# A change to a kernel

A Trainium2 kernel in raw Bass. Each change is traced through the code before it is run; then its result is given, and at the end why.

## The inputs

From the reference program:

~~~python
kernel_name = 'mk_adaln_d1_jaxref_r2_e56152'
_drawn_inputs = setup_inputs
def setup_inputs(seed: int=0):
    np.random.seed(seed)
    _w = jnp.asarray
    def _L0_attn_setup():
        import jax, jax.numpy as jnp
        import numpy as np
        EPS = 1e-12
        key = jax.random.key(seed)
        k1, k2 = jax.random.split(key)
        b, n, d = (4, 2048, 512)
        x = jax.random.normal(k1, (b, n, d), dtype=jnp.float32)
        W_qkva = jax.random.normal(k2, (3 * d, d), dtype=jnp.float32) * 0.02
        gamma = jnp.ones((d,), dtype=jnp.float32)
        return {'x': x, 'W_qkva': W_qkva, 'gamma': gamma}
    _L0_attn_in = _L0_attn_setup()
    def _L0_ffn_setup():
        import jax, jax.numpy as jnp
        import numpy as np
        BLOCK = 16
        _GRID = jnp.array([0.0, 0.5, 1.0, 1.5, 2.0, 3.0, 4.0, 6.0], dtype=jnp.float32)
        _MID = jnp.array([0.25, 0.75, 1.25, 1.75, 2.5, 3.5, 5.0], dtype=jnp.float32)
        def fp4_quant_dequant(x):
            shape = x.shape
            xb = x.reshape(shape[:-1] + (shape[-1] // BLOCK, BLOCK))
            scale = jnp.max(jnp.abs(xb), axis=-1, keepdims=True) / 6.0
            scale = jnp.maximum(scale, jnp.float32(1e-12))
            xn = xb / scale
            idx = jnp.searchsorted(_MID, jnp.abs(xn))
            q = _GRID[idx] * jnp.sign(xn) * scale
            return q.reshape(shape)
        def fp4_linear(x, w):
            xq = fp4_quant_dequant(x)
            wq = fp4_quant_dequant(w)
            return jnp.einsum('bsk,nk->bsn', xq, wq)
        key = jax.random.key(seed)
        k1, k2, k3, k4 = jax.random.split(key, 4)
        H, I = (512, 1408)
        x = jax.random.normal(k1, (4, 2048, H), dtype=jnp.float32)
        w_gate = jax.random.normal(k2, (I, H), dtype=jnp.float32) * 0.02
        w_up = jax.random.normal(k3, (I, H), dtype=jnp.float32) * 0.02
        w_down = jax.random.normal(k4, (H, I), dtype=jnp.float32) * 0.02
        return {'x': x, 'w_gate': w_gate, 'w_up': w_up, 'w_down': w_down}
    _L0_ffn_in = _L0_ffn_setup()
    _L0_c = _w((lambda *s: np.random.randn(*s).astype(np.float32) * 0.05)(2, 512))
    _L0_wmod = _w((lambda *s: np.random.randn(*s).astype(np.float32) * 0.05)(512, 6 * 512) * 512 ** (-0.5))
    _d = {'L0_attn_x': _L0_attn_in['x'], 'L0_attn_W_qkva': _L0_attn_in['W_qkva'], 'L0_attn_gamma': _L0_attn_in['gamma'], 'L0_ffn_w_gate': _L0_ffn_in['w_gate'], 'L0_ffn_w_up': _L0_ffn_in['w_up'], 'L0_ffn_w_down': _L0_ffn_in['w_down'], 'L0_c': _L0_c, 'L0_wmod': _L0_wmod}
    _x0 = _d['L0_attn_x']
    _d['L0_attn_x'] = jax.random.normal(jax.random.fold_in(jax.random.key(seed), 1), (2, 4096, 512), dtype=_x0.dtype)
    del _x0
    return _d
def setup_inputs(seed=0):
    import zlib
    import numpy as np
    out = dict(_drawn_inputs(seed))
    spreads = {'L0_attn_gamma': (1.0, 0.6)}
    factors = {'L0_ffn_w_gate': 2.689}
    for name, (base, spread) in spreads.items():
        noise = np.random.default_rng([zlib.crc32(name.encode()), seed]).standard_normal(out[name].shape)
        drawn = base * np.exp(spread * noise) if base else spread * noise
        out[name] = jnp.asarray(drawn.astype(out[name].dtype))
    for name, factor in factors.items():
        out[name] = (out[name] * factor).astype(out[name].dtype)
    return out
~~~

## The kernel

This version passes the check below. Parts that the changes do not touch are left out, as marked.

~~~python
from contextlib import ExitStack
import concourse.bass as bass
from concourse import mybir
ALU = mybir.AluOpType
ACT = mybir.ActivationFunctionType
AX = mybir.AxisListType
F32 = mybir.dt.float32
F16 = mybir.dt.float16
I32 = mybir.dt.int32
P = 128
LN_EPS = 1e-5
NORM_EPS = 1e-12
# ... lines 13 to 21 left out
def adaln_block_kernel(nc, x, w_qkva, gamma, w_gate, w_up, w_down, c, w_mod, out):
    B, S, D = x.shape
    F = w_gate.shape[0]
    KD = D // P
    KF = F // P
# ... lines 27 to 29 left out
    NT = S // P
    CH = D // P
    NQ = 3 * CH
    CHUNKS = [(s, min(GT, F - s)) for s in range(0, F, GT)]
    NC = len(CHUNKS)
    NBX, NBF = D // BLOCK, F // BLOCK
    assert D == GT and F % P == 0 and NC == 3 and NG % 2 == 0 and NT % 2 == 0
    x1_dram = nc.dram_tensor("x1_scratch", (B, S, D), F32, kind="Internal").ap()
    x_group = x.rearrange("b (g j p) d -> (b g) p j d", p=P, j=NJ)
    x1_group = x1_dram.rearrange("b (g j p) d -> (b g) p j d", p=P, j=NJ)
    x1_tile = x1_dram.rearrange("b (t p) d -> (b t) p d", p=P)
    out_tile = out.rearrange("b (t p) d -> (b t) p d", p=P)
    with ExitStack() as ctx:
        def sb(name, shape, dt=F32):
            return ctx.enter_context(nc.sbuf_tensor(name, shape, dt))
        def sem(name):
            return ctx.enter_context(nc.semaphore(name))
        wq_hi, wq_lo = (sb(f"wq_{h}", [P, KD, 3 * D], F16) for h in ("hi", "lo"))
        wgu_hi, wgu_lo = (sb(f"wgu_{h}", [P, KD, 2 * F], F16) for h in ("hi", "lo"))
        wd_hi, wd_lo = (sb(f"wd_{h}", [P, KF, D], F16) for h in ("hi", "lo"))
        one_ca, sa, one_cb, sbb, gb = (sb(n, [P, B, D]) for n in ("one_ca", "sa", "one_cb", "sbb", "gb"))
        ident = sb("ident", [P, P])
# ... lines 52 to 60 left out
        def col(name, n=1):
            if name not in cols:
                cols[name] = (sum(k for _, k in cols.values()), n)
            at, n = cols[name]
            assert at + n <= 64
            return small[:, at:at + n]
# ... lines 67 to 72 left out
        bank = [ctx.enter_context(nc.psum_tensor(f"bank{n}", [P, 512], F32)) for n in range(8)]
        LEAD = 3
        def wait(eng, s, value):
            if not (isinstance(value, int) and value <= 0):
                eng.wait_ge(s, value)
        def groups(eng, body):
            for b in range(B):
                for g in range(LEAD):
                    body(b * NG + g, g % 2, b, g == 0, False)
                with eng.Fori(b * NG + LEAD, b * NG + NG - 1, 2) as i:
                    body(i, 1, b, False, False)
                    body(i + 1, 0, b, False, False)
                body(b * NG + NG - 1, 1, b, False, True)
        def tiles(eng, body):
# ... lines 87 to 99 stand in the diff
        ga_size = view(CH * B).rearrange("p (c b) -> p c b", b=B)
        c_loaded, wmod_loaded, wq_loaded = sem("c_loaded"), sem("wmod_loaded"), sem("wq_loaded")
        ident_zero, ident_ready = sem("ident_zero"), sem("ident_ready")
        silu_ready, c_wide_ready = sem("silu_ready"), sem("c_wide_ready")
        mod_ready, mod_copied = sem("mod_ready"), sem("mod_copied")
        vec_turned = sem("vec_turned")
# ... lines 106 to 109 left out
        ROWS = [(part, dst, add) for part, dst, add in
                ((1, one_ca, 1.0), (0, sa, 0.0), (4, one_cb, 1.0), (3, sbb, 0.0), (5, gb, 0.0))]
        MOD = [(b, *row) for row in ROWS for b in range(B)]
        NMOD = len(MOD)
        with nc.Block() as block:
            @block.sync
            def _(sp):
                sp.dma_start(vec_rows[0:B * KD, :], c.rearrange("b (k p) -> (b k) p", p=P)).then_inc(c_loaded, 16)
                sp.dma_start(vec_rows[B * KD:NV, :], gamma.rearrange("(k p) -> k p", p=P)).then_inc(c_loaded, 16)
                sp.dma_start(wq_nat, w_qkva.rearrange("(n p) k -> p n k", p=P)).then_inc(wq_loaded, 16)
                sp.dma_start(wmod, w_mod.rearrange("(k p) n -> p k n", p=P)).then_inc(wmod_loaded, 16)
            @block.gpsimd
            def _(pool):
                pool.memset(ident[:, :], 0.0).then_inc(ident_zero, 1)
# ... lines 124 to 127 left out
                pool.affine_select(out=ident[:, :], in_=ident[:, :], compare_op=ALU.not_equal, fill=1.0,
# ... lines 129 to 133 left out
            def _(act):
                act.wait_ge(vec_turned, 1)
                act.activation(silu_c[:, :, :].rearrange("p k b -> p b k"),
                               bank[3][:, 0:B * KD].rearrange("p (b k) -> p b k", b=B), ACT.Silu).then_inc(silu_ready, 1)
                act.wait_ge(silu_ready, 1)
                act.activation(c_wide, silu_c[:, :, :].unsqueeze(3).broadcast_to([P, KD, B, P]),
                               ACT.Copy).then_inc(c_wide_ready, 1)
                act.wait_ge(gamma_scaled, 1)
                for n in range(KD * 3):
                    k, part = n // 3, n % 3
                    act.wait_ge(wq_turned, n + 1)
                    act.activation(wq_hi[:, k, part * D:(part + 1) * D], bank[4 + n % 4][:, :], ACT.Copy,
                                   scale=col("gamma_q", KD)[:, k:k + 1]).then_inc(wq_hi_ready, 1)
            @block.tensor
            def _(pe):
                pe.wait_ge(ident_ready, 1)
                pe.wait_ge(c_loaded, 32)
                pe.transpose(bank[3][:, 0:NV], vec_rows[:, :], ident[0:NV, 0:NV]).then_inc(vec_turned, 1)
                pe.wait_ge(wq_loaded, 16)
                for n in range(KD * 3):
                    k, part = n // 3, n % 3
                    if n >= 4:
                        pe.wait_ge(wq_split, n - 3)
                    for m in range(CH):
                        last = pe.transpose(bank[4 + n % 4][:, m * P:(m + 1) * P],
                                            wq_nat[:, part * CH + m, k * P:(k + 1) * P], ident[:, :])
# ... lines 160 to 170 left out
                for m in range(CH):
                    for k in range(KD):
                        at = 2 * D + m * P
# ... lines 174 to 177 left out
            def _(dve):
                step = [0]
                def then(ins):
                    step[0] += 1
                    ins.then_inc(setup_step, 1)
                    dve.wait_ge(setup_step, step[0])
# ... lines 184 to 202 left out
                for n in range(KD * 3):
                    k, part = n // 3, n % 3
                    at = slice(part * D, (part + 1) * D)
                    dve.wait_ge(wq_hi_ready, n + 1)
                    dve.scalar_tensor_tensor(wq_lo[:, k, at], bank[4 + n % 4][:, :], col("gamma_q", KD)[:, k:k + 1],
                                             wq_hi[:, k, at], ALU.mult, ALU.subtract).then_inc(wq_split, 1)
                for n, (b, part, dst, add) in enumerate(MOD):
                    dve.wait_ge(mod_ready, n + 1)
                    dve.tensor_scalar(dst[:, b, :], bank[n % 3][:, :], add, None, ALU.add).then_inc(mod_copied, 1)
# ... lines 212 to 245 left out
        for n, (w, at, width) in enumerate(PIECES):
            if w < 2:
                t0, nt = at // D, width // D
                for k in range(KD):
                    dst = [half[:, k, w * F + t0 * P:w * F + (t0 + nt) * P] for half in (wgu_hi, wgu_lo)]
                    TURNS.append((n, dst, [at + t * D + k * P for t in range(nt)]))
            else:
                m = at // F
                for k0 in range(0, KF, 4):
                    nk = min(4, KF - k0)
                    dst = [half[:, k0:k0 + nk, m * P:(m + 1) * P] for half in (wd_hi, wd_lo)]
# ... lines 257 to 270 left out
        with nc.Block() as block:
# ... lines 272 to 296 left out
            def _(act):
                def hi(t):
                    act.wait_ge(w_turned, t + 1)
                    act.activation(TURNS[t][1][0], turn_out(t), ACT.Copy).then_inc(w_hi_ready, 1)
# ... lines 301 to 323 left out
            def _(dve):
# ... lines 325 to 329 left out
                step = [0]
                def then(ins):
                    step[0] += 1
                    ins.then_inc(wk_step, 1)
                    dve.wait_ge(wk_step, step[0])
# ... lines 335 to 350 left out
                for n, (w, at, width) in enumerate(PIECES):
# ... lines 352 to 357 left out
                    dve.tensor_reduce(s, blocks, AX.X, ALU.max, apply_absolute_value=True).then_inc(wamax_ready, 1)
# ... lines 359 to 410 left out
        with nc.Block() as block:
            @block.sync
            def _(sp):
                def load_x(i, p):
                    wait(sp, xhat_ready, NJ * (i - 1))
                    sp.dma_start(xs[p], x_group[i]).then_inc(xs_loaded[p], 16)
                load_x(0, 0)
                load_x(1, 1)
                def group(i, p, b, first, last):
                    if not (b == B - 1 and last):
                        if not (b == B - 1 and isinstance(i, int) and i + 2 >= NGA):
                            sp.wait_ge(xhat_ready, NJ * (i + 1))
                            sp.dma_start(xs[p], x_group[i + 2]).then_inc(xs_loaded[p], 16)
                    if not (b == 0 and first):
                        sp.wait_ge(x1_ready, NJ * i)
                        sp.dma_start(x1_group[i - 1], xr[1 - p]).then_inc(x1_stored[1 - p], 16)
                    if not (b == 0 and first):
                        wait(sp, x1_stored[p], 8 * (i - p))
                    sp.dma_start(xr[p], x_group[i]).then_inc(xr_loaded[p], 16)
# ... lines 430 to 438 left out
                sp.wait_ge(x1_ready, NJ * NGA)
                sp.dma_start(x1_group[NGA - 1], xr[1]).then_inc(x1_stored[1], 16)
                for p in range(2):
                    sp.wait_ge(x1_stored[p], 8 * NGA)
            @block.gpsimd
            def _(pool):
                def adaln(i, p, b):
                    pool.wait_ge(mv_ready, NJ * (i + 1))
                    pool.tensor_tensor(rstd[:, p, :], mv[:, p, :, 1], ln_eps[:, 0:NJ], ALU.add).then_inc(var_ready, 1)
                    pool.wait_ge(var_ready, i + 1)
                    pool.tensor_tensor(rstd[:, p, :], rstd[:, p, :], minus_half[:, 0:NJ], ALU.pow).then_inc(rstd_ready, 1)
                    pool.wait_ge(rstd_ready, i + 1)
                    pool.tensor_tensor(shift[:, p, :], mv[:, p, :, 0], rstd[:, p, :], ALU.mult).then_inc(mr_ready, 1)
                    pool.wait_ge(mr_ready, i + 1)
                    pool.tensor_tensor(shift[:, p, :], shift[:, p, :], minus_one[:, 0:NJ], ALU.mult).then_inc(shift_ready, 1)
                    for j in range(NJ):
                        pool.wait_ge(xhat_ready, NJ * i + j + 1)
                        pool.tensor_tensor(u[p][:, j, :], u[p][:, j, :], one_ca[:, b, :], ALU.mult).then_inc(ca_ready, 1)
                        pool.wait_ge(ca_ready, NJ * i + j + 1)
                        pool.tensor_tensor(u[p][:, j, :], u[p][:, j, :], sa[:, b, :], ALU.add).then_inc(h_ready, 1)
                    pool.wait_ge(ssq_ready, NJ * (i + 1))
                    pool.tensor_tensor(spare[:, 0:1], spare[:, 1:2], spare[:, 2:3], ALU.mult)
                    pool.tensor_scalar(rnorm[:, p, :], ssq[:, p, :], NORM_EPS ** 2, None, ALU.max).then_inc(ssq_kept, 1)
                    pool.wait_ge(ssq_kept, i + 1)
                    pool.tensor_tensor(rnorm[:, p, :], rnorm[:, p, :], minus_half[:, 0:NJ], ALU.pow).then_inc(pow_ready, 1)
                    pool.wait_ge(pow_ready, i + 1)
                    pool.tensor_tensor(spare[:, 0:1], spare[:, 1:2], spare[:, 2:3], ALU.mult)
                    pool.tensor_scalar(rnorm[:, p, :], rnorm[:, p, :], float(D) ** 0.5 * 2.0 ** U_BITS, None,
                                       ALU.mult).then_inc(rnorm_ready, 1)
# ... lines 468 to 473 left out
            def _(act):
                def apply(i, p):
                    act.wait_ge(shift_ready, i + 1)
                    wait(act, xs_loaded[p], 8 * (i - p) + 16)
                    wait(act, uT_turned, KD * (i - 1))
                    for j in range(NJ):
                        act.activation(u[p][:, j, :], xs[p][:, j, :], ACT.Identity, scale=rstd[:, p, j:j + 1],
                                       bias=shift[:, p, j:j + 1]).then_inc(xhat_ready, 1)
                def squares(i, p):
                    for j in range(NJ):
                        act.wait_ge(h_ready, NJ * i + j + 1)
                        wait(act, ssq_ready, NJ * i + j)
# ... lines 486 to 492 left out
                def hi(i, p):
                    for k in range(KD):
                        act.wait_ge(uT_turned, KD * i + k + 1)
                        if k == 0:
                            wait(act, q_ready, CH * (i - 1))
                        act.activation(uT_hi[p][:, k, :], t_bank[k % 2][:, :], ACT.Copy).then_inc(uT_hi_ready, 1)
                def decays(i, m):
                    act.wait_ge(a_ready, CH * i + m + 1)
                    wait(act, state_ready, CH * i + m - 1)
# ... lines 502 to 507 left out
                def group(i, p, b, first, last):
                    more = not (b == B - 1 and last)
# ... lines 510 to 523 left out
            def _(pe):
                def turn_u(i, p):
                    pe.wait_ge(u_ready, NJ * (i + 1))
                    for k in range(KD):
                        if k < 2:
                            wait(pe, x1_ready, NJ * (i - 2) + 3 + k)
                            wait(pe, uT_ready, KD * i - 1 + k)
# ... lines 531 to 536 left out
                def products(i, p, m):
                    if m == 0:
                        pe.wait_ge(uT_ready, KD * (i + 1))
                    wait(pe, mix_ready, CH * i + m - 1)
                    for part, dst, ready in ((2, a_bank, a_ready), (1, kv_bank, kv_ready), (0, q_bank, q_ready)):
                        at = slice(part * D + m * P, part * D + (m + 1) * P)
# ... lines 543 to 548 left out
                        last.then_inc(ready, 1)
# ... lines 550 to 575 left out
            def _(dve):
                def stats(i, p):
                    wait(dve, xs_loaded[p], 8 * (i - p) + 16)
                    wait(dve, shift_ready, i - 1)
                    for j in range(NJ):
                        dve.bn_stats(bn[:, p, j, :], xs[p][:, j, :]).then_inc(bn_ready, 1)
                def mean_var(i, p):
                    for j in range(NJ):
                        dve.bn_aggr(mv[:, p, j, :], bn[:, p, j, :]).then_inc(mv_ready, 1)
# ... lines 585 to 589 left out
                def mix(i, p, b, m, first):
                    dve.wait_ge(decay_ready, CH * i + m + 1)
                    dve.wait_ge(kv_ready, CH * i + m + 1)
                    dve.tensor_tensor_scan(state[m], decay[m % 2], kv_bank[m % 2][:, :],
                                           0.0 if first else state[m][:, GT - 1:GT],
# ... lines 595 to 597 left out
                    wait(dve, mix_turned, NJ * (i - 1))
                    dve.scalar_tensor_tensor(mixT[p][:, m, :], q_bank[m % 2][:, :], ga[:, m, b:b + 1], state[m],
                                             ALU.mult, ALU.mult).then_inc(mix_ready, 1)
                def add_x(i, p):
                    wait(dve, xr_loaded[p], 8 * (i - p) + 16)
# ... lines 603 to 606 left out
                stats(0, 0)
                dve.wait_ge(bn_ready, NJ)
                mean_var(0, 0)
                stats(1, 1)
                dve.wait_ge(bn_ready, 2 * NJ)
                mean_var(1, 1)
                lo(0, 0)
                def group(i, p, b, first, last, has_second=True):
                    mix(i, p, b, 0, first)
                    mix(i, p, b, 1, first)
                    if not (b == 0 and first):
                        add_x(i - 1, 1 - p)
                    mix(i, p, b, 2, first)
                    if not (b == B - 1 and last):
                        lo(i + 1, 1 - p)
                    if has_second:
                        stats(i + 2, p)
                    mix(i, p, b, 3, first)
                    if has_second:
                        mean_var(i + 2, p)
                for b in range(B):
                    end = b == B - 1
                    for g in range(LEAD):
                        group(b * NG + g, g % 2, b, g == 0, False)
                    with dve.Fori(b * NG + LEAD, b * NG + NG - 3, 2) as i:
# ... lines 632 to 638 left out
        xn_in = [view(D) for _ in range(2)]
        x_res = [view(D) for _ in range(2)]
        xn = [view(D) for _ in range(2)]
# ... lines 642 to 644 left out
        xT_hi = [view(D // 2).bitcast(F16).rearrange("p (k t) -> p k t", k=KD) for _ in range(2)]
        xT_lo = [view(D // 2).bitcast(F16).rearrange("p (k t) -> p k t", k=KD) for _ in range(2)]
        h = [view(F) for _ in range(2)]
        y_h, e_h = view(F), view(F)
        s_h = [view(NBF) for _ in range(2)]
        r_h, sn_h = view(NBF), [view(NBF) for _ in range(2)]
        hT_hi = [view(F // 2).bitcast(F16).rearrange("p (k t) -> p k t", k=KF) for _ in range(2)]
        hT_lo = [view(F // 2).bitcast(F16).rearrange("p (k t) -> p k t", k=KF) for _ in range(2)]
        gated = [view(D) for _ in range(2)]
        fst = sb("fst", [P, 2, 16])
        BN, MEAN, VAR, RSTD, MR, SMAX, TWO_P, PH, DSC, HK = (slice(0, 6), slice(6, 7), slice(7, 8), slice(8, 9),
# ... lines 656 to 662 stand in the diff
        r_loaded = [sem(f"r_loaded{p}") for p in range(2)]
        o_stored = [sem(f"o_stored{p}") for p in range(2)]
        names = ("fbn fmv fvar frstd fmr fshift fxhat fcb fh xamax xs_ xr_ xz xy xe xt xn_ xsn xq xturn xhi xlo "
                 "gate up silu hid hamax hs hr hsmax htwo hp hz hy he ht hn hk hsn hq dsc hturn hhi hlo down gat fout")
        F_ = {n: sem("f_" + n) for n in names.split()}
        with nc.Block() as block:
            @block.sync
# ... lines 670 to 692 stand in the diff
                    sp.wait_ge(o_stored[p], 8 * NTA)
            @block.gpsimd
            def _(pool):
                def adaln(i, p, b):
                    st = fst[:, p, :]
                    pool.wait_ge(F_["fmv"], i + 1)
                    pool.tensor_tensor(st[:, RSTD], st[:, VAR], ln_eps[:, 0:1], ALU.add).then_inc(F_["fvar"], 1)
                    pool.wait_ge(F_["fvar"], i + 1)
                    pool.tensor_tensor(st[:, RSTD], st[:, RSTD], minus_half[:, 0:1], ALU.pow).then_inc(F_["frstd"], 1)
                    pool.wait_ge(F_["frstd"], i + 1)
                    pool.tensor_tensor(st[:, MR], st[:, MEAN], st[:, RSTD], ALU.mult).then_inc(F_["fmr"], 1)
                    pool.wait_ge(F_["fmr"], i + 1)
                    pool.tensor_tensor(st[:, MR], st[:, MR], minus_one[:, 0:1], ALU.mult).then_inc(F_["fshift"], 1)
                    pool.wait_ge(F_["fxhat"], i + 1)
                    pool.tensor_tensor(xn[p], xn[p], one_cb[:, b, :], ALU.mult).then_inc(F_["fcb"], 1)
                    pool.wait_ge(F_["fcb"], i + 1)
                    pool.tensor_tensor(xn[p], xn[p], sbb[:, b, :], ALU.add).then_inc(F_["fh"], 1)
                def xq(i, p, b):
                    pool.wait_ge(F_["xs_"], i + 1)
                    pool.tensor_tensor(sn_x[p], s_x[p], col("x_minus_k", B)[:, b:b + 1].broadcast_to([P, NBX]),
                                       ALU.mult).then_inc(F_["xsn"], 1)
                    pool.wait_ge(F_["xsn"], i + 1)
                    pool.wait_ge(F_["xn_"], i + 1)
                    pool.tensor_tensor(xn[p].rearrange("p (b k) -> p b k", k=BLOCK),
                                       e_x.rearrange("p (b k) -> p b k", k=BLOCK),
                                       sn_x[p].unsqueeze(2).broadcast_to([P, NBX, BLOCK]), ALU.mult).then_inc(F_["xq"], 1)
                def h_scales(i, p):
                    pool.wait_ge(F_["htwo"], i + 1)
                    wait(pool, F_["hq"], i - 1)
                    pool.tensor_tensor(fst[:, p, HK], fst[:, p, TWO_P], h_minus[:, 0:1], ALU.mult).then_inc(F_["hk"], 1)
                    pool.wait_ge(F_["hk"], i + 1)
                    pool.tensor_tensor(sn_h[p], s_h[p], fst[:, p, HK].broadcast_to([P, NBF]),
                                       ALU.mult).then_inc(F_["hsn"], 1)
                    pool.wait_ge(F_["hp"], i + 1)
                    wait(pool, F_["gat"], i - 1)
                    pool.tensor_tensor(fst[:, p, DSC], fst[:, p, PH], col("down_scale"), ALU.mult).then_inc(F_["dsc"], 1)
                def add_x(i, p):
                    pool.wait_ge(F_["gat"], i + 1)
# ... lines 731 to 744 stand in the diff
                add_x(NTA - 1, 1)
            @block.scalar
            def _(act):
                def apply(i, p):
                    act.wait_ge(F_["fshift"], i + 1)
                    wait(act, f_loaded[p], 8 * (i - p) + 16)
                    wait(act, F_["xturn"], i - 1)
                    act.activation(xn[p], xn_in[p], ACT.Identity, scale=fst[:, p, RSTD],
                                   bias=fst[:, p, MR]).then_inc(F_["fxhat"], 1)
                def y_of_x(i, p):
                    act.wait_ge(F_["xz"], i + 1)
                    wait(act, F_["xn_"], i)
                    act.activation(y_x, xn[p], ACT.Copy, scale=2.0 ** -22).then_inc(F_["xy"], 1)
# ... lines 758 to 764 stand in the diff
                    q = (p * NC + n) % 2
                    act.wait_ge(F_["gate"], NC * i + n + 1)
                    if n == 0:
                        wait(act, F_["hturn"], len(HT) * (i - 1))
                    act.activation(h[p][:, at:at + w], g_bank[q][:, 0:w], ACT.Silu,
                                   scale=col("gate_scale", B)[:, b:b + 1]).then_inc(F_["silu"], 1)
                def h_hi(i, p, n):
# ... lines 772 to 801 stand in the diff
            @block.tensor
            def _(pe):
# ... lines 804 to 839 stand in the diff
                    m = 0
                    for n, (k0, nk) in enumerate(HT):
# ... lines 842 to 864 stand in the diff
                def stats(i, p):
                    st = fst[:, p, :]
                    wait(dve, f_loaded[p], 8 * (i - p) + 16)
                    wait(dve, F_["fxhat"], i - 1)
                    dve.bn_stats(st[:, BN], xn_in[p]).then_inc(F_["fbn"], 1)
                def mean_var(i, p):
# ... lines 871 to 901 stand in the diff
                    q = (p * NC + n) % 2
                    dve.wait_ge(F_["silu"], NC * i + n + 1)
# ... lines 904 to 942 stand in the diff
                                      ALU.mult).then_inc(F_["hq"], 1)
                def h_lo(i, p, n):
# ... lines 945 to 980 stand in the diff
                gate_out(NTA - 1, 1, B - 1)
_INS = ['L0_attn_x', 'L0_attn_W_qkva', 'L0_attn_gamma', 'L0_ffn_w_gate', 'L0_ffn_w_up', 'L0_ffn_w_down', 'L0_c',
        'L0_wmod']
_OUTS = [((2, 4096, 512), 'float32')]
def kernel(**inputs):
    import numpy as _np
# ... lines 987 to 1002 left out
~~~

## The check

Each version is built for the chip and then run in the instruction-level simulator with its race detector on. The run must end, and the outputs must be finite and agree with the reference within bounds. A version can fail by a data race, a semaphore race, a deadlock, NaN or inf, wrong values, a read of memory that it has not written, or a refusal by the build. The simulator fills memory that was never written with NaN and refuses most reads of bytes that still belong to an earlier tile.

## Change 1, to the kernel above

~~~diff
--- before.py
+++ after.py
@@ -87,13 +87,13 @@
             for b in range(B):
                 after = b + 1 if b + 1 < B else None
                 for t in range(LEAD):
-                    body(b * NT + t, t % 2, b, t == 0, False, b)
+                    body(b * NT + t, t % 2, b, t == 0, False, b, b)
                 with eng.Fori(b * NT + LEAD, b * NT + NT - 3, 2) as i:
-                    body(i, 1, b, False, False, b)
-                    body(i + 1, 0, b, False, False, b)
-                body(b * NT + NT - 3, 1, b, False, False, b)
-                body(b * NT + NT - 2, 0, b, False, False, after)
-                body(b * NT + NT - 1, 1, b, False, True, after)
+                    body(i, 1, b, False, False, b, b)
+                    body(i + 1, 0, b, False, False, b, b)
+                body(b * NT + NT - 3, 1, b, False, False, b, after)
+                body(b * NT + NT - 2, 0, b, False, False, after, after)
+                body(b * NT + NT - 1, 1, b, False, True, after, after)
         wmod = view(KD * 6 * D).rearrange("p (k n) -> p k n", k=KD)
         wq_nat = view(NQ * D).rearrange("p (n k) -> p n k", n=NQ)
         c_wide = view(KD * B * P).rearrange("p (k b m) -> p k b m", k=KD, b=B)
@@ -656,7 +656,7 @@
                                                          slice(9, 10), slice(10, 11), slice(11, 12), slice(12, 13),
                                                          slice(13, 14), slice(14, 15))
         NTA = B * NT
-        g_bank, up_bank, ft_bank, d_bank = bank[0:2], bank[2:4], bank[4:6], bank[6:8]
+        g_bank, up_bank, ft_bank, d_bank = bank[0:2], bank[2:4], bank[4:7], bank[7]
         HT = [(k0, min(4, KF - k0)) for k0 in range(0, KF, 4)]
         assert len(HT) == NC
         f_loaded = [sem(f"f_loaded{p}") for p in range(2)]
@@ -670,23 +670,24 @@
             def _(sp):
                 sp.dma_start(xn_in[0], x1_tile[0]).then_inc(f_loaded[0], 16)
                 sp.dma_start(xn_in[1], x1_tile[1]).then_inc(f_loaded[1], 16)
-                def tile(i, p, b, more=True, start=False):
+                def tile(i, p, more=True, start=False):
                     if more:
-                        sp.wait_ge(F_["fxhat"], i + 1)
-                        sp.dma_start(xn_in[p], x1_tile[i + 2]).then_inc(f_loaded[p], 16)
+                        sp.wait_ge(F_["fxhat"], i + 2)
+                        sp.dma_start(xn_in[1 - p], x1_tile[i + 3]).then_inc(f_loaded[1 - p], 16)
                     if not start:
                         sp.wait_ge(F_["fout"], i)
                         sp.dma_start(out_tile[i - 1], gated[1 - p]).then_inc(o_stored[1 - p], 16)
                     wait(sp, F_["fout"], i - 1)
                     sp.dma_start(x_res[p], x1_tile[i]).then_inc(r_loaded[p], 16)
+                sp.wait_ge(F_["fxhat"], 1)
+                sp.dma_start(xn_in[0], x1_tile[2]).then_inc(f_loaded[0], 16)
                 for t in range(LEAD):
-                    tile(t, t % 2, 0, True, t == 0)
-                with sp.Fori(LEAD, NTA - 3, 2) as i:
-                    tile(i, 1, 0)
-                    tile(i + 1, 0, 0)
-                tile(NTA - 3, 1, 1)
-                tile(NTA - 2, 0, 1, False)
-                tile(NTA - 1, 1, 1, False)
+                    tile(t, t % 2, True, t == 0)
+                with sp.Fori(LEAD, NTA - 5, 2) as i:
+                    tile(i, 1)
+                    tile(i + 1, 0)
+                for t in range(NTA - 5, NTA):
+                    tile(t, t % 2, t + 3 < NTA)
                 sp.wait_ge(F_["fout"], NTA)
                 sp.dma_start(out_tile[NTA - 1], gated[1]).then_inc(o_stored[1], 16)
                 for p in range(2):
@@ -731,14 +732,16 @@
                     wait(pool, r_loaded[p], 8 * (i - p) + 16)
                     pool.tensor_tensor(gated[p], gated[p], x_res[p], ALU.add).then_inc(F_["fout"], 1)
                 adaln(0, 0, 0)
+                adaln(1, 1, 0)
                 xq(0, 0, 0)
-                adaln(1, 1, 0)
-                def tile(i, p, b, first, last, ahead2):
-                    if not (b == B - 1 and last):
-                        xq(i + 1, 1 - p, b + last)
+                xq(1, 1, 0)
+                adaln(2, 0, 0)
+                def tile(i, p, b, first, last, b2, b3):
+                    if b3 is not None:
+                        adaln(i + 3, 1 - p, b3)
                     h_scales(i, p)
-                    if ahead2 is not None:
-                        adaln(i + 2, p, ahead2)
+                    if b2 is not None:
+                        xq(i + 2, p, b2)
                     if not (b == 0 and first):
                         add_x(i - 1, 1 - p)
                 tiles(pool, tile)
@@ -758,7 +761,7 @@
                 def x_hi(i, p):
                     act.wait_ge(F_["xturn"], i + 1)
                     wait(act, F_["up"], NC * (i - 1))
-                    act.activation(xT_hi[p].rearrange("p k t -> p (k t)"), ft_bank[1][:, :],
+                    act.activation(xT_hi[p].rearrange("p k t -> p (k t)"), ft_bank[0][:, :],
                                    ACT.Copy).then_inc(F_["xhi"], 1)
                 def silu(i, p, b, n):
                     at, w = CHUNKS[n]
@@ -772,30 +775,33 @@
                     k0, nk = HT[n]
                     act.wait_ge(F_["hturn"], len(HT) * i + n + 1)
                     act.activation(hT_hi[p][:, k0:k0 + nk, :].rearrange("p k t -> p (k t)"),
-                                   ft_bank[n % 2][:, 0:nk * P], ACT.Copy).then_inc(F_["hhi"], 1)
+                                   ft_bank[n][:, 0:nk * P], ACT.Copy).then_inc(F_["hhi"], 1)
                 def y_of_h(i, p):
                     act.wait_ge(F_["hz"], i + 1)
                     wait(act, F_["hn"], i)
                     act.activation(y_h, h[p], ACT.Copy, scale=2.0 ** -22).then_inc(F_["hy"], 1)
                 apply(0, 0)
+                apply(1, 1)
                 y_of_x(0, 0)
-                apply(1, 1)
                 x_hi(0, 0)
-                def tile(i, p, b, first, last, ahead2):
-                    more = not (b == B - 1 and last)
-                    if more:
-                        y_of_x(i + 1, 1 - p)
-                    silu(i, p, b, 0)
+                y_of_x(1, 1)
+                apply(2, 0)
+                silu(0, 0, 0, 0)
+                def tile(i, p, b, first, last, b2, b3):
                     silu(i, p, b, 1)
+                    if b3 is not None:
+                        apply(i + 3, 1 - p)
+                    silu(i, p, b, 2)
                     if not (b == 0 and first):
                         for n in range(len(HT)):
                             h_hi(i - 1, 1 - p, n)
-                    if more:
+                    if not (b == B - 1 and last):
                         x_hi(i + 1, 1 - p)
-                    silu(i, p, b, 2)
                     y_of_h(i, p)
-                    if ahead2 is not None:
-                        apply(i + 2, p)
+                    if b2 is not None:
+                        y_of_x(i + 2, p)
+                    if not (b == B - 1 and last):
+                        silu(i + 1, 1 - p, b + last, 0)
                 tiles(act, tile)
                 for n in range(len(HT)):
                     h_hi(NTA - 1, 1, n)
@@ -804,36 +810,34 @@
                 def turn_x(i, p):
                     pe.wait_ge(F_["xq"], i + 1)
                     wait(pe, F_["xlo"], i)
-                    wait(pe, F_["hlo"], len(HT) * (i - 2) + 2)
+                    wait(pe, F_["hlo"], len(HT) * (i - 2) + 1)
                     for k in range(KD):
-                        last = pe.transpose(ft_bank[1][:, k * P:(k + 1) * P], xn[p][:, k * P:(k + 1) * P], ident[:, :])
+                        last = pe.transpose(ft_bank[0][:, k * P:(k + 1) * P], xn[p][:, k * P:(k + 1) * P], ident[:, :])
                     last.then_inc(F_["xturn"], 1)
-                def gate_up(i, p, n):
+                def product(i, p, n, part, dst, ready):
                     at, w = CHUNKS[n]
-                    q = (p * NC + n) % 2
+                    cut = slice(part * F + at, part * F + at + w)
+                    m = 0
+                    for k in range(KD):
+                        for v, wt in ((xT_hi, wgu_hi), (xT_hi, wgu_lo), (xT_lo, wgu_hi)):
+                            last = pe.matmul(dst[(p * NC + n) % 2][:, 0:w], v[p][:, k, :], wt[:, k, cut],
+                                             start=(m == 0), stop=(m == 3 * KD - 1))
+                            m += 1
+                    last.then_inc(ready, 1)
+                def gate(i, p, n):
                     if n == 0:
                         pe.wait_ge(F_["xlo"], i + 1)
                     wait(pe, F_["hid"], NC * i + n - 1)
-                    for part, dst, ready in ((0, g_bank, "gate"), (1, up_bank, "up")):
-                        cut = slice(part * F + at, part * F + at + w)
-                        m = 0
-                        for k in range(KD):
-                            for v, wt in ((xT_hi, wgu_hi), (xT_hi, wgu_lo), (xT_lo, wgu_hi)):
-                                last = pe.matmul(dst[q][:, 0:w], v[p][:, k, :], wt[:, k, cut],
-                                                 start=(m == 0), stop=(m == 3 * KD - 1))
-                                m += 1
-                        last.then_inc(F_[ready], 1)
-                def turn_h(i, p, i1):
+                    product(i, p, n, 0, g_bank, F_["gate"])
+                def up(i, p, n):
+                    product(i, p, n, 1, up_bank, F_["up"])
+                def turn_h(i, p):
                     pe.wait_ge(F_["hq"], i + 1)
+                    pe.wait_ge(F_["xlo"], i + 2 if not (isinstance(i, int) and i == NTA - 1) else NTA)
+                    wait(pe, F_["hlo"], len(HT) * i)
                     for n, (k0, nk) in enumerate(HT):
-                        if n == 0:
-                            wait(pe, F_["hlo"], len(HT) * i)
-                        elif n == 1:
-                            pe.wait_ge(F_["xlo"], i1)
-                        else:
-                            pe.wait_ge(F_["hlo"], len(HT) * i + 1)
                         for k in range(nk):
-                            last = pe.transpose(ft_bank[n % 2][:, k * P:(k + 1) * P],
+                            last = pe.transpose(ft_bank[n][:, k * P:(k + 1) * P],
                                                 h[p][:, (k0 + k) * P:(k0 + k + 1) * P], ident[:, :])
                         last.then_inc(F_["hturn"], 1)
                 def down(i, p):
@@ -842,23 +846,26 @@
                         pe.wait_ge(F_["hlo"], len(HT) * i + n + 1)
                         for k in range(k0, k0 + nk):
                             for v, wt in ((hT_hi, wd_hi), (hT_hi, wd_lo), (hT_lo, wd_hi)):
-                                last = pe.matmul(d_bank[p][:, :], v[p][:, k, :], wt[:, k, :],
+                                last = pe.matmul(d_bank[:, :], v[p][:, k, :], wt[:, k, :],
                                                  start=(m == 0), stop=(m == 3 * KF - 1))
                                 m += 1
                     last.then_inc(F_["down"], 1)
                 turn_x(0, 0)
-                def tile(i, p, b, first, last, ahead2):
-                    gate_up(i, p, 0)
-                    gate_up(i, p, 1)
+                def tile(i, p, b, first, last, b2, b3):
+                    gate(i, p, 0)
+                    up(i, p, 0)
+                    gate(i, p, 1)
+                    up(i, p, 1)
+                    gate(i, p, 2)
                     if not (b == 0 and first):
-                        turn_h(i - 1, 1 - p, i + 1)
+                        turn_h(i - 1, 1 - p)
+                    up(i, p, 2)
                     if not (b == B - 1 and last):
                         turn_x(i + 1, 1 - p)
-                    gate_up(i, p, 2)
                     if not (b == 0 and first):
                         down(i - 1, 1 - p)
                 tiles(pe, tile)
-                turn_h(NTA - 1, 1, NTA)
+                turn_h(NTA - 1, 1)
                 down(NTA - 1, 1)
             @block.vector
             def _(dve):
@@ -871,31 +878,40 @@
                     dve.bn_aggr(fst[:, p, 6:8], fst[:, p, BN]).then_inc(F_["fmv"], 1)
                 def blocks(t):
                     return t.rearrange("p (b k) -> p b k", k=BLOCK)
-                def quantise_x(i, p):
+                def x_max(i, p):
                     dve.wait_ge(F_["fh"], i + 1)
                     wait(dve, F_["xsn"], i - 1)
                     dve.tensor_reduce(s_x[p], blocks(xn[p]), AX.X, ALU.max,
                                       apply_absolute_value=True).then_inc(F_["xamax"], 1)
+                def x_scale(i, p):
                     dve.wait_ge(F_["xamax"], i + 1)
                     dve.tensor_scalar(s_x[p], s_x[p], 1.0 / 6.0, SCALE_EPS, ALU.mult, ALU.max).then_inc(F_["xs_"], 1)
+                def x_recip(i, p):
                     dve.wait_ge(F_["xs_"], i + 1)
                     dve.reciprocal(r_x, s_x[p]).then_inc(F_["xr_"], 1)
+                def x_z(i, p):
                     dve.wait_ge(F_["xr_"], i + 1)
                     dve.scalar_tensor_tensor(blocks(xn[p]), blocks(xn[p]), Z_FACTOR,
                                              r_x.unsqueeze(2).broadcast_to([P, NBX, BLOCK]),
                                              ALU.mult, ALU.mult).then_inc(F_["xz"], 1)
+                def x_exponent(i, p):
                     dve.wait_ge(F_["xz"], i + 1)
                     wait(dve, F_["xq"], i)
                     dve.tensor_scalar(e_x.bitcast(I32), xn[p].bitcast(I32), EXPONENT, HALF_BIT,
                                       ALU.bitwise_and, ALU.bitwise_or).then_inc(F_["xe"], 1)
+                def x_magic(i, p):
                     dve.wait_ge(F_["xe"], i + 1)
                     dve.wait_ge(F_["xy"], i + 1)
                     dve.scalar_tensor_tensor(y_x, e_x, MAGIC, y_x, ALU.max, ALU.add).then_inc(F_["xt"], 1)
+                def x_round(i, p):
                     dve.wait_ge(F_["xt"], i + 1)
                     dve.scalar_tensor_tensor(e_x, e_x, MAGIC, y_x, ALU.max, ALU.subtract).then_inc(F_["xn_"], 1)
+                def quantise_x(i, p):
+                    for step in (x_max, x_scale, x_recip, x_z, x_exponent, x_magic, x_round):
+                        step(i, p)
                 def x_lo(i, p):
                     dve.wait_ge(F_["xhi"], i + 1)
-                    dve.tensor_tensor(xT_lo[p].rearrange("p k t -> p (k t)"), ft_bank[1][:, :],
+                    dve.tensor_tensor(xT_lo[p].rearrange("p k t -> p (k t)"), ft_bank[0][:, :],
                                       xT_hi[p].rearrange("p k t -> p (k t)"), ALU.subtract).then_inc(F_["xlo"], 1)
                 def hidden(i, p, b, n):
                     at, w = CHUNKS[n]
@@ -904,39 +920,45 @@
                     dve.wait_ge(F_["up"], NC * i + n + 1)
                     dve.scalar_tensor_tensor(h[p][:, at:at + w], up_bank[q][:, 0:w], col("up_scale", B)[:, b:b + 1],
                                              h[p][:, at:at + w], ALU.mult, ALU.mult).then_inc(F_["hid"], 1)
-                def quantise_h(i, p, ahead2):
-                    st = fst[:, p, :]
+                def h_max(i, p):
                     dve.wait_ge(F_["hid"], NC * (i + 1))
                     wait(dve, F_["hsn"], i - 1)
                     dve.tensor_reduce(s_h[p], blocks(h[p]), AX.X, ALU.max,
                                       apply_absolute_value=True).then_inc(F_["hamax"], 1)
+                def h_scale(i, p):
                     dve.wait_ge(F_["hamax"], i + 1)
                     dve.tensor_scalar(s_h[p], s_h[p], 1.0 / 6.0, SCALE_EPS, ALU.mult, ALU.max).then_inc(F_["hs"], 1)
+                def h_largest(i, p):
+                    dve.wait_ge(F_["hs"], i + 1)
+                    wait(dve, F_["dsc"], i - 1)
+                    dve.tensor_reduce(fst[:, p, SMAX], s_h[p], AX.X, ALU.max).then_inc(F_["hsmax"], 1)
+                def h_recip(i, p):
                     dve.wait_ge(F_["hs"], i + 1)
                     dve.reciprocal(r_h, s_h[p]).then_inc(F_["hr"], 1)
-                    wait(dve, F_["dsc"], i - 1)
-                    dve.tensor_reduce(st[:, SMAX], s_h[p], AX.X, ALU.max).then_inc(F_["hsmax"], 1)
+                def h_power(i, p):
+                    st = fst[:, p, :]
                     dve.wait_ge(F_["hsmax"], i + 1)
                     dve.tensor_scalar(st[:, TWO_P].bitcast(I32), st[:, SMAX].bitcast(I32), EXPONENT, EXPONENT,
                                       ALU.bitwise_and, ALU.bitwise_xor).then_inc(F_["htwo"], 1)
                     dve.tensor_scalar(st[:, PH].bitcast(I32), st[:, SMAX].bitcast(I32), EXPONENT, None,
                                       ALU.bitwise_and).then_inc(F_["hp"], 1)
+                def h_z(i, p):
                     dve.wait_ge(F_["hr"], i + 1)
                     dve.scalar_tensor_tensor(blocks(h[p]), blocks(h[p]), Z_FACTOR,
                                              r_h.unsqueeze(2).broadcast_to([P, NBF, BLOCK]),
                                              ALU.mult, ALU.mult).then_inc(F_["hz"], 1)
+                def h_exponent(i, p):
                     dve.wait_ge(F_["hz"], i + 1)
                     dve.tensor_scalar(e_h.bitcast(I32), h[p].bitcast(I32), EXPONENT, HALF_BIT,
                                       ALU.bitwise_and, ALU.bitwise_or).then_inc(F_["he"], 1)
-                    if ahead2 is not None:
-                        stats(i + 2, p)
+                def h_magic(i, p):
                     dve.wait_ge(F_["he"], i + 1)
                     dve.wait_ge(F_["hy"], i + 1)
                     dve.scalar_tensor_tensor(y_h, e_h, MAGIC, y_h, ALU.max, ALU.add).then_inc(F_["ht"], 1)
+                def h_round(i, p):
                     dve.wait_ge(F_["ht"], i + 1)
                     dve.scalar_tensor_tensor(e_h, e_h, MAGIC, y_h, ALU.max, ALU.subtract).then_inc(F_["hn"], 1)
-                    if ahead2 is not None:
-                        mean_var(i + 2, p)
+                def h_quantised(i, p):
                     dve.wait_ge(F_["hn"], i + 1)
                     dve.wait_ge(F_["hsn"], i + 1)
                     dve.tensor_tensor(blocks(h[p]), blocks(e_h), sn_h[p].unsqueeze(2).broadcast_to([P, NBF, BLOCK]),
@@ -945,36 +967,60 @@
                     k0, nk = HT[n]
                     dve.wait_ge(F_["hhi"], len(HT) * i + n + 1)
                     dve.tensor_tensor(hT_lo[p][:, k0:k0 + nk, :].rearrange("p k t -> p (k t)"),
-                                      ft_bank[n % 2][:, 0:nk * P],
+                                      ft_bank[n][:, 0:nk * P],
                                       hT_hi[p][:, k0:k0 + nk, :].rearrange("p k t -> p (k t)"),
                                       ALU.subtract).then_inc(F_["hlo"], 1)
                 def gate_out(i, p, b):
                     dve.wait_ge(F_["down"], i + 1)
                     dve.wait_ge(F_["dsc"], i + 1)
                     wait(dve, o_stored[p], 8 * (i - p))
-                    dve.scalar_tensor_tensor(gated[p], d_bank[p][:, :], fst[:, p, DSC], gb[:, b, :],
+                    dve.scalar_tensor_tensor(gated[p], d_bank[:, :], fst[:, p, DSC], gb[:, b, :],
                                              ALU.mult, ALU.mult).then_inc(F_["gat"], 1)
-                for i in range(2):
-                    stats(i, i)
+                for i in range(3):
+                    stats(i, i % 2)
                     dve.wait_ge(F_["fbn"], i + 1)
-                    mean_var(i, i)
-                quantise_x(0, 0)
+                    mean_var(i, i % 2)
+                    if i == 1:
+                        quantise_x(0, 0)
                 x_lo(0, 0)
-                def tile(i, p, b, first, last, ahead2):
-                    more = not (b == B - 1 and last)
-                    if more:
-                        quantise_x(i + 1, 1 - p)
-                    hidden(i, p, b, 0)
+                quantise_x(1, 1)
+                hidden(0, 0, 0, 0)
+                def tile(i, p, b, first, last, b2, b3):
                     hidden(i, p, b, 1)
                     if not (b == 0 and first):
                         for n in range(len(HT)):
                             h_lo(i - 1, 1 - p, n)
-                    if more:
+                    hidden(i, p, b, 2)
+                    if not (b == B - 1 and last):
                         x_lo(i + 1, 1 - p)
-                    hidden(i, p, b, 2)
-                    quantise_h(i, p, ahead2)
+                    def x_step(step):
+                        if b2 is not None:
+                            step(i + 2, p)
+                    h_max(i, p)
+                    x_step(x_max)
+                    h_scale(i, p)
+                    x_step(x_scale)
+                    h_recip(i, p)
+                    x_step(x_recip)
+                    h_largest(i, p)
+                    x_step(x_z)
+                    h_power(i, p)
+                    h_z(i, p)
+                    x_step(x_exponent)
+                    if b3 is not None:
+                        stats(i + 3, 1 - p)
+                    h_exponent(i, p)
+                    x_step(x_magic)
+                    h_magic(i, p)
+                    if b3 is not None:
+                        mean_var(i + 3, 1 - p)
+                    x_step(x_round)
+                    if not (b == B - 1 and last):
+                        hidden(i + 1, 1 - p, b + last, 0)
+                    h_round(i, p)
                     if not (b == 0 and first):
                         gate_out(i - 1, 1 - p, b - first)
+                    h_quantised(i, p)
                 tiles(dve, tile)
                 for n in range(len(HT)):
                     h_lo(NTA - 1, 1, n)
~~~

### Trace

1. Hunks in diff order.
 - `tiles`: `body` gets two batch arguments, for tile i+2 and for tile i+3.
 - Banks: `ft_bank` becomes banks 4 to 6, `d_bank` becomes the single bank 7.
 - sync: x1 tiles load three ahead into `xn_in[1 - p]`; semaphores `f_loaded`, `fxhat`.
 - gpsimd: `adaln(i + 3)` opens a tile, `xq(i + 2)` follows `h_scales`.
 - scalar: `x_hi` reads bank 4, `h_hi` reads bank 4+n; new prologue and tile order with `apply(i + 3)` and `silu(i + 1, ..., 0)`.
 - tensor: `gate_up` is split into `gate` and `up`; `turn_h` takes three banks; new order.
 - vector: `quantise_x` and `quantise_h` are cut into single steps and interleaved; `stats(i + 3)`, `mean_var(i + 3)`; `hidden(i + 1, ..., 0)`.

2. Sizes and `tiles`. S = 4096, so NT = 32, NTA = 64, NC = 3, and HT = (0,4), (4,4), (8,3). For b = 0 the tiles are 0, 1, 2, then the loop i = 3, 5, ..., 27 covering 3 to 28, then 29, 30, 31. Tile 29 has i+3 = 32, in batch 1: `body(b * NT + NT - 3, 1, b, False, False, b, after)` agrees. Tiles 30 and 31 take `after` for both. For b = 1, `after` is None, so b3 is None for 61 to 63 and b2 for 62 and 63. The indices close.

3. sync. Before its tiles it loads x1 tiles 0, 1 and, after `fxhat` reaches 1, tile 2 into `xn_in[0]`. `tile(0)` waits for `fxhat` 2 and loads tile 3 into `xn_in[1]`, which apply(1) has finished reading. The loop i = 3, 5, ..., 57 covers tiles 3 to 58, and `range(NTA - 5, NTA)` covers 59 to 63, with loads only at 59 and 60 (tiles 62 and 63). `stats(2)` waits for `f_loaded[0]` at 8*2+16 = 32, both loads of that slot. `stats(3)` waits for `f_loaded[1]` at 8*(3-1)+16 = 32. This closes.

4. Prologue: does it finish? DVE runs stats and mean_var for 0 and 1, quantise_x(0), then stats(2). `wait(dve, F_["fxhat"], i - 1)` asks for 1, which apply(0) gives. The `fst` slot 0 has been read by apply(0) by then. ACT runs apply(0), apply(1), y_of_x(0), x_hi(0), y_of_x(1), apply(2), silu(0,0). Pool runs adaln(0), adaln(1), xq(0), xq(1), adaln(2). DVE continues with mean_var(2), x_lo(0), quantise_x(1), hidden(0,0).
 - x_hi(0) needs `xturn` 1: PE turn_x(0) needs `xq` 1, which Pool xq(0) gives.
 - xq(1) needs `xn_` 2, from quantise_x(1), which needs `xy` 2, from y_of_x(1); ACT issues that before apply(2).
 - apply(2) needs `fshift` 3 and `xturn` 1; adaln(2) needs `fmv` 3, given by mean_var(2).
 - silu(0,0) needs `gate` 1, and hidden(0,0) needs `silu` 1 and `up` 1.
 No cycle appears, and every engine reaches tile 0. The counts at that point are `fmv` 3, `fshift` 3, `silu` 1, `hid` 1.

5. Shared scratch in the prologue. `e_x` is overwritten for tile 1 only after `wait(dve, F_["xq"], i)` at 1; `y_x` only after `wait(act, F_["xn_"], i)` at 1. `xn[0]` is overwritten by apply(2) after `xturn` 1. Those overwrites are ordered by completion semaphores.

6. Tile 0 on ACT, with b3 = 0:
 `silu(i, p, b, 1)`
 `apply(i + 3, 1 - p)`
 `silu(i, p, b, 2)`.
 silu(0,1) takes `silu` to 2. apply(3) starts with `act.wait_ge(F_["fshift"], i + 1)`, that is `fshift` 4. Who gives the fourth increment? `fshift` is raised once per adaln, and adaln 0 to 2 have given 3. Only adaln(3) can give it.

7. Pool tile 0 begins `adaln(i + 3, 1 - p, b3)`, which is adaln(3), and its first wait is `pool.wait_ge(F_["fmv"], i + 1)`, that is `fmv` 4. `fmv` is raised by `dve.bn_aggr(...)` in mean_var, and the DVE prologue's `for i in range(3)` gave 3. The fourth comes from mean_var(3), which DVE tile 0 issues as `mean_var(i + 3, 1 - p)`.

8. Where does DVE issue mean_var(3)? The order of DVE tile 0 is hidden(0,1), hidden(0,2), x_lo(1), h_max(0), and so on, then stats(3), h_exponent, x_magic, h_magic, mean_var(3). hidden(0,2) stands before it and waits `dve.wait_ge(F_["silu"], NC * i + n + 1)`, that is `silu` 3. The third increment is silu(0,2).

9. silu(0,2) is the ACT instruction after apply(3). The Trainium skill's TensorE page states that ACT and DVE queues are strict FIFO, and each engine has its own instruction stream, so ACT cannot pass its own wait to reach silu(0,2). The cycle is:
 ACT apply(3), waiting for `fshift` 4;
 Pool adaln(3), waiting for `fmv` 4;
 DVE hidden(0,2), waiting for `silu` 3, ahead of mean_var(3);
 ACT silu(0,2), behind apply(3).
 Could another increment satisfy one of these? `fshift` rises only in adaln, `fmv` only in mean_var, and `silu` only in the ACT function; none of the remaining issuers is ahead of a blocked instruction. The cycle holds on every schedule.

10. Where the other engines stop. PE finishes gate(0,2) (`hid` 1 is met), up(0,2) and turn_x(1), then waits in tile 1 at `pe.wait_ge(F_["xlo"], i + 1)`, 2. x_lo(1) stands behind hidden(0,2), so 2 never comes. sync loads tiles 3 and 4 and stops in tile(1) at `fout` 1. Every queue is stopped.

11. Is there an earlier fault? The single `d_bank` needs gat(i-1) before down(i). The wait at the top of `down` is left out; down(0) is first issued in tile 1, which is never reached. The same holds for `turn_h` on three banks, first run in tile 1: it waits for `xlo` i+2 and `hlo` 3*i.
 In tile 0, bank 4 gets turn_x(1) after `wait(pe, F_["xlo"], i)` at 1, so x_lo(0) has read it. Gate chunk 2 goes to bank 0 after `hid` 1; up chunk 2 goes to bank 2 after that same wait. hidden(0,0) waited for both `silu` 1 and `up` 1, so both banks are free. No race is met before the stop.

12. Build: the split steps keep the passing code's operands and dtypes, and `ft_bank[n][:, 0:nk * P]` stays within 512 fp32 columns. No new buffer is allocated. Nothing here points to a refusal for space or operands.

13. Weighing: the cycle of steps 6 to 9 is certain, is met in the first FFN tile, and comes before any doubtful reuse of bank 7. apply for tile i+3 was put before silu(i,2), while its statistics stand after hidden(i,2), which needs silu(i,2). The forecast is a deadlock.

Verdict before the run: it deadlocks (chance of passing: 2 in 100).

### Result

The version deadlocked.

~~~text
DeadlockException: Deadlock detected!
simulate(): machine quiescent with 15 timeline(s) still parked — deadlock:
  Core 0: PL waits for DVE, DVE waits for ACT, ACT waits for PL.
  The program has branches, so an instruction said to be still to come may never run.
  Core 0: PL is stuck at I-5962 (TensorTensor, kernel.py:700): f_fmv (Sem176) is 3 and must be >= 4. DVE I-9214 (BNStatsAggregate, kernel.py:878) would add 1, but 
~~~

## Trying a fix

Steps 6 to 9 found it: PL at line 700 needs `f_fmv` 4, has 3; the message cuts off after DVE's I-9214, line 878, the missing `bn_aggr`. `apply(i + 3, 1 - p)` must follow the `silu`, `y_of_h` and `y_of_x` calls that DVE awaits before `mean_var`.

~~~diff
--- before.py
+++ after.py
@@ -790,6 +790,4 @@
                 def tile(i, p, b, first, last, b2, b3):
                     silu(i, p, b, 1)
-                    if b3 is not None:
-                        apply(i + 3, 1 - p)
                     silu(i, p, b, 2)
                     if not (b == 0 and first):
@@ -801,4 +799,6 @@
                     if b2 is not None:
                         y_of_x(i + 2, p)
+                    if b3 is not None:
+                        apply(i + 3, 1 - p)
                     if not (b == B - 1 and last):
                         silu(i + 1, 1 - p, b + last, 0)
~~~

DVE now reaches `mean_var(i + 3)` with `silu(i, 2)`, `x_hi(i + 1)`, `y_of_h(i)` and `y_of_x(i + 2)` already issued, so `adaln(i + 3)` can feed `apply(i + 3)`. `silu(i + 1, 0)` follows, as in the prologue, and `hidden(i + 1, 0)` stands after `mean_var`. The remaining risk is the single `d_bank`: `down(i - 1)` relies on `hlo`, issued after `gate_out(i - 2)` on DVE, rather than on `gat`. That order probably suffices. Chance of passing: 82 in 100.

The patched version passed the check.

The run confirms that `apply(i + 3, 1 - p)` after `y_of_x(i + 2, p)` clears the fault, and that the single `d_bank` passes here; the patched version was not run on a chip. The patch cures it and keeps the three-tile prefetch. It gives up the apply's place between `silu(i, p, b, 1)` and `silu(i, p, b, 2)`; on Pool, `h_scales(i, p)` still waits behind `adaln(i + 3, 1 - p, b3)`. By the same order, a place after `silu(i + 1, 1 - p, b + last, 0)` should also do.

## Why change 1 failed

The deciding rule is the order in the code, with the strict FIFO queues of the Trainium skill's TensorE page: a wait holds back everything behind it on its engine. The kernel before the change issued `apply(i + 2, p)` last in the ACT tile, after every silu, so nothing that its statistics needed stood behind its wait. No increment can come from elsewhere, so a chip would hang too; not run.

The trace in hindsight. The forecast was right, by the real cause; steps 6 to 9 decided it. Step 11 is false in "first issued in tile 1, which is never reached": PE enters tile 1 and stops at its first gate wait, `xlo` 2, as step 10 says; it is `down(0)` that is not reached. Step 11 is also false in "The wait at the top of `down` is left out": the lines after `def down(i, p):` are printed, `m = 0` and the loop over `HT`, and no wait stands above that loop. The reuse of the single `d_bank` is ordered by the `hlo` waits inside the loop, because DVE issues h_lo(i) after gate_out(i-1). The patched version leaves those lines unchanged and passed, so the simulator found no fault there; that settles nothing about a chip.

To carry over. When a change moves a wait or its producer, as a deeper prefetch does, follow the wait through every engine to its producer, and check that nothing ahead of the producer on its queue waits, directly or through another engine, for an instruction behind the moved wait.
